# A change to a kernel

A Trainium2 kernel in raw Bass. Each change is traced through the code before it is run; then its result is given, and at the end why.

## The inputs

From the reference program:

~~~python
kernel_name = 'mk_sandwich_d2_jaxref_r8_096dd7'
~~~

The reference program's inputs, by name, type and shape:

~~~text
L0_attn_x: float32 [8, 512, 128]
L0_attn_W_qkv: float32 [128, 384]
L0_attn_ln_gamma: float32 [8]
L0_attn_ln_beta: float32 [8]
L0_attn_W_proj: float32 [128, 128]
L0_attn_b_proj: float32 [128]
L0_ffn_wqkv: float32 [2, 128, 1536]
L0_ffn_q_scale: float32 [2, 64]
L0_ffn_k_scale: float32 [2, 64]
L0_ffn_wo: float32 [2, 512, 128]
L0_ffn_ln_g: float32 [2, 128]
L0_ffn_ln_b: float32 [2, 128]
L0_ffn_w1: float32 [2, 128, 682]
L0_ffn_b1: float32 [2, 682]
L0_ffn_w2: float32 [2, 341, 128]
L0_ffn_b2: float32 [2, 128]
L1_attn_u: float32 [128]
L1_attn_W: float32 [384, 128]
L1_attn_b: float32 [384]
L1_attn_gamma: float32 [128]
L1_attn_beta: float32 [128]
L1_ffn_Wg: float32 [128, 8]
L1_ffn_bg: float32 [8]
L1_ffn_W1: float32 [8, 128, 512]
L1_ffn_b1: float32 [8, 512]
L1_ffn_W2: float32 [8, 512, 128]
L1_ffn_b2: float32 [8, 128]
~~~

## The kernel

This version passes the check below. Parts that the changes do not touch are left out, as marked.

~~~python
from contextlib import ExitStack
import numpy as np
import concourse.bass as bass
from concourse import mybir
F32 = mybir.dt.float32
I32, U32 = mybir.dt.int32, mybir.dt.uint32
BF16 = mybir.dt.bfloat16
ALU = mybir.AluOpType
ACT = mybir.ActivationFunctionType
AX = mybir.AxisListType.X
ds = bass.ds
P = 128
B, T = 8, 512
NT = B * T // P
NB = T // P
WIN = 64
NG = NT // 4
EPS = 1e-5
WH, WD = 16, 8
WP = WH // 2
LH, LD = 8, 64
LP = LH // 2
INNER = LH * LD
# ... lines 24 to 27 left out
E, H, HCH = 8, 512, 4
NEG = -1e30
def pipeline(count, stages):
    for k in range(count + max(lag for _, lag in stages)):
        for stage, lag in stages:
            if 0 <= k - lag < count:
                stage(k - lag)
def window_attention(nc, ps, X, Y, x, w_qkv, ln_gamma, ln_beta, w_proj, b_proj, c_ident):
    with ExitStack() as ctx:
        def sb(name, shape, dt=F32):
            return ctx.enter_context(nc.sbuf_tensor("wa_" + name, shape, dt))
        def sem(name):
            return nc.alloc_semaphore("wa_" + name)
# ... lines 41 to 45 left out
        ident = sb("ident", [P, P])
# ... lines 47 to 54 left out
        qk = sb("qk", [P, 2 * P])
# ... lines 56 to 59 left out
        mx = sb("mx", [P, WH])
        prob = sb("prob", [P, WH, WIN])
        pT = sb("pT", [P, WP, P])
        rden = sb("rden", [P, WH])
        o, oT = sb("o", [P, P]), sb("oT", [P, P])
        y, yn = sb("y", [P, 2, P]), sb("yn", [P, P])
        T_X, T_QK, T_IO, T_Y, T_S = 0, 1, 2, 3, 4
        HH, HP = WH // 2, WP // 2
        XT, OT, YP = slice(2 * P, 3 * P), slice(3 * P, 4 * P), slice(0, P)
        x_in, const_in = sem("x_in"), sem("const_in")
        zeroed, spread_sb, columns = sem("zeroed"), sem("spread_sb"), sem("columns")
# ... lines 71 to 78 left out
        qT_ps, kT_ps, qT_sb, kT_sb, v_sb = sem("qT_ps"), sem("kT_ps"), sem("qT_sb"), sem("kT_sb"), sem("v_sb")
        scored, maxed, shifted, expd = sem("scored"), sem("maxed"), sem("shifted"), sem("expd")
        pT_ps, pT_sb, pv_ps, recip, o_sb = sem("pT_ps"), sem("pT_sb"), sem("pv_ps"), sem("recip"), sem("o_sb")
        oT_ps, oT_sb, proj_ps, y_sb = sem("oT_ps"), sem("oT_sb"), sem("proj_ps"), sem("y_sb")
        yn_sb, added, out = sem("yn_sb"), sem("added"), sem("out")
        N_CONST, N_ZERO = 7, 8
        L_IN, L_XT, L_QKV, L_S, L_P, L_O, L_ADD, L_OUT = 0, 1, 2, 3, 4, 5, 6, 7
# ... lines 86 to 100 left out
        def _(pool):
# ... lines 102 to 128 left out
            def normalize_result(n):
                slot = (n + L_ADD) % 2
# ... lines 131 to 136 left out
            def scale_k(n):
                pool.wait_ge(qk_sb, n + 1)
                pool.wait_ge(kz_sb, n)
                pool.tensor_tensor(kg[:, :].rearrange("p (g d) -> p g d", d=WD),
                                   qk[:, P:2 * P].rearrange("p (g d) -> p g d", d=WD),
                                   gam[:, :].unsqueeze(1).to_broadcast([P, WH, WD]), ALU.mult).then_inc(scaled, 1)
# ... lines 143 to 150 left out
            def next_input(n):
                slot = (n + L_OUT) % 2
                pool.tensor_scalar(Y[:, n + 8, :], X[:, n, :], mv[:, slot, 2, 0:1], rs[:, 2:3],
                                   ALU.subtract, ALU.mult).then_inc(out, 1)
# ... lines 155 to 163 left out
        def _(pe):
            pe.wait_ge(const_in, 16 * N_CONST)
            pe.wait_ge(zeroed, N_ZERO)
            pe.wait_ge(weights, 5)
            def turn_x(n):
                pe.wait_ge(normed, n + 1)
                pe.wait_ge(y_sb, max(0, n - 4))
                pe.wait_ge(oT_sb, max(0, n - 4))
                pe.transpose(ps[:, T_IO, XT], xn[:, n % 2, :], ident[:, :]).then_inc(xT_ps, 1)
            def qkv(n):
                pe.wait_ge(xT_sb, n + 1)
                pe.wait_ge(qT_sb, n)
                pe.matmul(ps[:, T_QK, 0:2 * P], xnT[:, :], wqk[:, :], start=True, stop=True).then_inc(qk_ps, 1)
                pe.wait_ge(v_sb, n)
# ... lines 178 to 183 left out
            def turn_q(n):
                pe.wait_ge(qk_sb, n + 1)
                pe.transpose(ps[:, T_QK, 0:P], qk[:, 0:P], ident[:, :]).then_inc(qT_ps, 1)
            def turn_k(n):
                pe.wait_ge(kz_sb, n + 1)
                pe.wait_ge(pT_sb, 2 * max(0, n - 2) + (1 if n >= 2 else 0))
# ... lines 190 to 192 left out
            def score(n, half):
                pe.wait_ge(qT_sb, n + 1)
                pe.wait_ge(kT_sb, n + 1)
                pe.wait_ge(shifted, max(0, 2 * n - 1 + half))
# ... lines 197 to 206 left out
            def turn_p(n, half):
                pe.wait_ge(expd, 2 * n + 1 + half)
# ... lines 209 to 212 left out
                mm.then_inc(pT_ps, 1)
            def turn_p_0(n):
                pe.wait_ge(kT_sb, min(n + 2, NT))
                turn_p(n, 0)
            def turn_p_1(n):
                pe.wait_ge(o_sb, n)
                turn_p(n, 1)
            def attend(n):
                pe.wait_ge(pT_sb, 2 * n + 2)
                pe.wait_ge(v_sb, n + 1)
# ... lines 223 to 226 left out
                mm.then_inc(pv_ps, 1)
            def turn_o(n):
                pe.wait_ge(o_sb, n + 1)
                pe.wait_ge(y_sb, n)
                pe.wait_ge(v_sb, min(n + 4, NT))
                pe.wait_ge(xT_sb, min(n + 5, NT))
                pe.transpose(ps[:, T_IO, OT], o[:, :], ident[:, :]).then_inc(oT_ps, 1)
            def project(n):
                pe.wait_ge(oT_sb, n + 1)
                pe.matmul(ps[:, T_IO, YP], oT[:, :], wproj[:, :], start=True, stop=True).then_inc(proj_ps, 1)
# ... lines 237 to 239 left out
        def _(act):
            act.preload_act_table_set("natural_log_exp_and_others")
            act.wait_ge(zeroed, N_ZERO)
            act.wait_ge(columns, 2)
            def copy_xT(n):
                act.wait_ge(xT_ps, n + 1)
                act.wait_ge(v_ps, n)
                act.copy(xnT[:, :], ps[:, T_IO, XT]).then_inc(xT_sb, 1)
            def square(n):
                act.wait_ge(qk_ps, n + 1)
                act.wait_ge(varsum, n)
                act.activation(sq[:, :], ps[:, T_QK, 0:2 * P], ACT.Square).then_inc(squared, 1)
            def group_rstd(n):
# ... lines 253 to 256 left out
                act.activation(grs[:, :], gvar[:, :], ACT.Exp, scale=-0.5).then_inc(grstd, 1)
            def copy_v(n):
                act.wait_ge(v_ps, n + 1)
                act.wait_ge(xT_ps, min(n + 2, NT))
                act.wait_ge(pv_ps, max(0, n - 2))
                act.copy(vz[:, n % 3, :, :, :, 0:WD],
                         ps[:, T_IO, 0:2 * P].rearrange("p (w c a d) -> p w c a d", w=2, a=2, d=WD)).then_inc(v_sb, 1)
            def copy_q(n):
# ... lines 265 to 268 left out
            def copy_k(n):
                act.wait_ge(kT_ps, n + 1)
                act.wait_ge(scored, 2 * n)
                act.copy(kT[:, :, :].rearrange("p j k -> p (j k)"), ps[:, T_X, :]).then_inc(kT_sb, 1)
            def exps(n, half):
                act.wait_ge(shifted, 2 * n + 1 + half)
                part = prob[:, HH * half:HH * half + HH, :]
                act.activation(part, part, ACT.Exp).then_inc(expd, 1)
            def exps_0(n):
                exps(n, 0)
            def exps_1(n):
                exps(n, 1)
            def copy_pT(n, half):
                act.wait_ge(pT_ps, 2 * n + 1 + half)
                act.wait_ge(pv_ps, n)
                act.copy(pT[:, HP * half:HP * half + HP, :].rearrange("p c n -> p (c n)"),
                         ps[:, T_Y if half else T_X, :]).then_inc(pT_sb, 1)
            def copy_pT_0(n):
                copy_pT(n, 0)
            def copy_pT_1(n):
                copy_pT(n, 1)
            def copy_oT(n):
                act.wait_ge(oT_ps, n + 1)
                act.wait_ge(proj_ps, n)
                act.copy(oT[:, :], ps[:, T_IO, OT]).then_inc(oT_sb, 1)
# ... lines 294 to 297 left out
        def _(dve):
            dve.wait_ge(zeroed, N_ZERO)
            dve.wait_ge(const_in, 16 * N_CONST)
            for k, (row, column) in enumerate(((gam, gam_col), (bet, bet_col))):
                dve.tensor_tensor(spread[:, k, :].rearrange("p (g d) -> p g d", d=WD),
                                  ident[:, :].rearrange("p (g d) -> p g d", d=WD),
                                  row[:, :].unsqueeze(1).to_broadcast([P, WH, WD]), ALU.mult).then_inc(spread_sb, 1)
# ... lines 305 to 313 left out
            dve.tensor_scalar(wsum[:, :], wsum[:, :], 1.0 / WD, None, ALU.mult).then_inc(weights, 1)
            dve.wait_ge(weights, 4)
            dve.tensor_tensor(wqk[:, :].rearrange("p (g d) -> p g d", d=WD), wg,
                              wsum[:, :].unsqueeze(2).to_broadcast([P, 2 * WH, WD]), ALU.subtract).then_inc(weights, 1)
# ... lines 318 to 350 left out
            def qk_normal(n):
# ... lines 352 to 354 left out
                dve.tensor_tensor(g3(qk), ps[:, T_QK, 0:2 * P].rearrange("p (g d) -> p g d", d=WD),
                                  grs[:, :].unsqueeze(2).to_broadcast([P, 2 * WH, WD]), ALU.mult).then_inc(qk_sb, 1)
# ... lines 357 to 363 left out
            def softmax_shift(n, half):
                dve.wait_ge(maxed, 2 * n + 1 + half)
                dve.wait_ge(pT_ps, max(0, 2 * n - 1 + half))
                dve.tensor_tensor(prob[:, HH * half:HH * half + HH, :].rearrange("p (r j) k -> p r j k", j=4),
                                  scores_of(half), maxima_of(half).unsqueeze(3).to_broadcast([P, 2, 4, WIN]),
                                  ALU.subtract).then_inc(shifted, 1)
# ... lines 370 to 381 left out
            def divide(n):
                res = ps[:, T_Y, 0:WH * (WD + 1)].rearrange("p (h d) -> p h d", d=WD + 1)
                dve.wait_ge(pv_ps, n + 1)
                dve.reciprocal(rden[:, :].unsqueeze(2), res[:, :, WD:WD + 1]).then_inc(recip, 1)
                dve.wait_ge(recip, n + 1)
                dve.wait_ge(oT_ps, n)
                dve.tensor_tensor(o[:, :].rearrange("p (h d) -> p h d", d=WD), res[:, :, 0:WD],
                                  rden[:, :].unsqueeze(2).to_broadcast([P, WH, WD]), ALU.mult).then_inc(o_sb, 1)
            pipeline(NT, [(input_stats, L_IN), (result_stats, L_ADD), (sum_stats, L_OUT), (input_meanvar, L_IN),
                          (result_meanvar, L_ADD), (sum_meanvar, L_OUT), (group_variance, L_QKV), (max_0, L_S),
                          (qk_normal, L_QKV), (shift_0, L_S), (max_1, L_S), (shift_1, L_S), (add_bias, L_O), (divide, L_P)])
def local_transformer(nc, ps, Y, A, w_qkv, q_scale, k_scale, w_o, ln_g, ln_b, w_1, b_1, w_2, b_2,
                      c_ident, c_shift, c_carry, c_masks, c_rot):
    with ExitStack() as ctx:
        def sb(name, shape, dt=F32):
            return ctx.enter_context(nc.sbuf_tensor("lt_" + name, shape, dt))
        def sem(name):
# ... lines 399 to 405 stand in the diff
        wqkv, wo = sb("wqkv", [P, 3 * INNER]), sb("wo", [P, 4, P])
        hT = sb("hT", [P, P])
        sq = sb("sq", [P, 2 * INNER])
        ssum, rn = sb("ssum", [P, 2 * LH]), sb("rn", [P, 2 * LH])
        raw = sb("raw", [P, 2 * INNER])
# ... lines 411 to 438 stand in the diff
        hT_ps, hT_sb, qk_ps, v_ps = sem("hT_ps"), sem("hT_sb"), sem("qk_ps"), sem("v_ps")
        squared, summed, above, logged, rnorm, united = (sem("squared"), sem("summed"), sem("above"),
                                                           sem("logged"), sem("rnorm"), sem("united"))
        cos_done, sin_done, roped, qkT_ps, q_sb, k_sb, v_sb = (sem("cos_done"), sem("sin_done"), sem("roped"),
# ... lines 443 to 456 stand in the diff
            for dst, src in ((ident[:, :], c_ident), (shift[:, :], c_shift), (carry[:, :], c_carry)):
                sp.dma_start(dst, src).then_inc(turn_in, 16)
            sp.dma_start(rot_base[:, :, :], c_rot.rearrange("p (i k) -> p i k", i=NB)).then_inc(const_in, 16)
            half = LD // 2
            def shift_half(l, g):
                m = l * NG + g
                sp.wait_ge(a_sb, l * NT + 4 * g + 4)
                sp.wait_ge(fcen, max(0, m - RING + 1))
                sp.dma_start(older[0:1, m % RING, :, :], A[P - 1:P, 4 * g:4 * g + 4, 64:P]).then_inc(moved[m % RING], 16)
                sp.dma_start(older[1:P, m % RING, :, :], A[0:P - 1, 8 + 4 * g:12 + 4 * g, 64:P])\
                    .then_inc(moved[m % RING], 16)
            for l in range(0, LAYERS):
                sp.wait_ge(a_sb, l * NT)
                one = ds(l, 1)
                sp.dma_start(wqkv[:, :], w_qkv[one, :, :].rearrange("a p n -> (a p) n")).then_inc(qkv_in, 16)
                for i, scale in enumerate((q_scale, k_scale)):
                    row = scale[one, :]
                    sp.dma_start(qk_scale[:, 0, i, :], row.to_broadcast([P, LD])).then_inc(scale_in, 16)
# ... lines 475 to 478 left out
                if l == 0:
                    sp.dma_start(masks[:, :, :], c_masks.rearrange("p (i k) -> p i k", k=P)).then_inc(masks_in, 16)
                sp.dma_start(wo[:, :, :], w_o[one, :, :].rearrange("a (c p) n -> p (a c) n", p=P)).then_inc(attn_w, 16)
                sp.wait_ge(y_sb, l * NG)
                sp.dma_start(w1[:, :], w_1[one, :, :].rearrange("a p n -> (a p) n")).then_inc(ffn_w, 16)
                for c, (at, size) in enumerate(HC):
                    sp.dma_start(w2[0:size, c, :], w_2[one, at:at + size, :].rearrange("a p n -> (a p) n"))\
                        .then_inc(ffn_w, 16)
                    sp.dma_start(b1a[0:size, c:c + 1], b_1[one, at:at + size].rearrange("a p -> p a"))\
                        .then_inc(ffn_w, 16)
                    sp.dma_start(b1g[0:size, c:c + 1], b_1[one, HID + at:HID + at + size].rearrange("a p -> p a"))\
# ... lines 490 to 492 left out
                sp.dma_start(b2[:, :], b_2[one, :].to_broadcast([P, P])).then_inc(ffn_w, 16)
                sp.wait_ge(zeroed, N_ZERO)
                for g in range(NG):
                    shift_half(l, g)
# ... lines 497 to 509 stand in the diff
                pool.wait_ge(rot_ready, l + 1)
                def rotate(n):
                    m = l * NT + n
                    pool.wait_ge(raw_sb, 2 * m + 2)
                    pool.wait_ge(roped, m)
                    u = raw[:, :].rearrange("p (a h d) -> p a h d", a=2, d=LD)
                    t = t_sin[:, :].rearrange("p (a h d) -> p a h d", a=2, d=LD)
                    r = rot[:, n // 8, 1, :, :]
                    for to, frm in ((slice(0, half), slice(half, LD)), (slice(half, LD), slice(0, half))):
                        pool.tensor_tensor(t[:, :, :, to], u[:, :, :, frm],
                                           r[:, :, to].unsqueeze(2).to_broadcast([P, 2, LH, half]), ALU.mult)\
                            .then_inc(sin_done, 1)
                def rope(n):
                    m = l * NT + n
                    pool.wait_ge(cos_done, m + 1)
# ... lines 525 to 531 stand in the diff
                    pool.tensor_tensor(frs[:, :], var[:, :], eps4[:, :], ALU.add).then_inc(feps, 1)
                    pool.wait_ge(feps, m + 1)
                    pool.tensor_tensor(frs[:, :], frs[:, :], power4[:, :], ALU.pow).then_inc(frstd, 1)
                def add_b2(g):
                    m = l * NG + g
                    pool.wait_ge(y_sb, m)
                    pool.tensor_tensor(ab2[:, :, :], A[:, ds(8 + 4 * g, 4), :],
                                       b2[:, :].unsqueeze(1).to_broadcast([P, 4, P]), ALU.add).then_inc(ab2_sb, 1)
                pool.wait_ge(ffn_w, 16 * N_FFN_W * (l + 1))
                pipeline(NG, [(add_b2, 3), (rsqrt, 0)])
        @block.tensor
        def _(pe):
            pe.wait_ge(turn_in, 16 * N_TURN)
            for l in range(0, LAYERS):
# ... lines 546 to 552 stand in the diff
                    pe.matmul(ps[64:128, T_H, 0:2], Y[:, n, 64:128], carry[:, 0:2], start=False, stop=True)\
                        .then_inc(hT_ps, 1)
                def qk(n):
                    m = l * NT + n
                    pe.wait_ge(hT_sb, m + 1)
# ... lines 558 to 562 left out
                    for i in range(2):
                        pe.matmul(ps[:, T_QK + i, :], hT[:, :], wqkv[:, i * INNER:(i + 1) * INNER],
                                  start=True, stop=True).then_inc(qk_ps, 1)
                def values(n):
# ... lines 567 to 573 stand in the diff
                    m = l * NT + n
                    ahead = l * NT + min(n + 1, NT - 1)
                    pe.wait_ge(united, m + 1)
                    pe.wait_ge(raw_sb, 2 * ahead + 2)
                    pe.wait_ge(cos_done, ahead + 1)
                    for c in range(8):
                        mm = pe.transpose(ps[:, T_QK + c // 4, P * (c % 4):P * (c % 4) + P],
                                          t_cos[:, m % 2, P * c:P * c + P], ident[:, :])
                    mm.then_inc(qkT_ps, 1)
# ... lines 583 to 589 stand in the diff
                        pe.matmul(ps[:, T_S + r, :], ident16[:, :], masks16[:, min(i, 1), :],
                                  start=True, stop=False, skip_group_check=True)
                    pe.wait_ge(q_sb, m + 1)
                    pe.wait_ge(k_sb, m + 1)
                    for c in range(LP):
                        for w in range(2):
                            for r in range(2):
                                rows = slice(64 * r, 64 * r + 64)
                                k_own = kT[rows, b, c, :, :, :].rearrange("p a s k -> p (a s) k")
                                at = i % 2
                                keys = k_own[:, at::2, :] if w else k_own[:, at:4 - at:3 - 2 * at, :]
                                mm = pe.matmul(ps[64 * w:64 * w + 64, T_S + r, P * c:P * c + P],
                                               qT[rows, c, 64 * w:64 * w + 64], keys,
                                               start=False, stop=True, skip_group_check=True)
# ... lines 604 to 612 stand in the diff
                def turn_p_1(n):
                    turn_p(n, 1)
                def attend(n):
                    m = l * NT + n
# ... lines 617 to 650 stand in the diff
                    pe.wait_ge(fhn, m + 1)
                    pe.wait_ge(fT_sb, m)
                    for t in range(4):
                        mm = pe.transpose(ps[:, F_T, P * t:P * t + P], hn[:, t, :], ident[:, :])
                    mm.then_inc(fT_ps, 1)
                def f_up(g):
                    m = l * NG + g
                    pe.wait_ge(fT_sb, m + 1)
                    for c, (at, size) in enumerate(HC):
                        pe.wait_ge(hid_sb, 3 * m + (c - 1 if c else 0))
                        for bank, col in ((F_A, at), (F_G, HID + at)):
# ... lines 662 to 675 left out
        def _(act):
            for l in range(0, LAYERS):
                act.preload_act_table_set("natural_log_exp_and_others")
                def copy_hT(n):
# ... lines 680 to 683 left out
                    act.copy(hT[:, :], ps[:, T_H, 0:P]).then_inc(hT_sb, 1)
                def copy_raw(n, i):
# ... lines 686 to 689 left out
                    act.copy(raw[:, i * INNER:(i + 1) * INNER], ps[:, T_QK + i, :]).then_inc(raw_sb, 1)
                def copy_raw_q(n):
                    copy_raw(n, 0)
                def copy_raw_k(n):
                    copy_raw(n, 1)
                def square(n):
# ... lines 696 to 698 left out
                    act.activation(sq[:, :], raw[:, :], ACT.Square).then_inc(squared, 1)
                def rnorms(n):
# ... lines 701 to 705 left out
                    act.activation(rn[:, :], rn[:, :], ACT.Ln, bias=1e-24).then_inc(logged, 1)
                    act.wait_ge(logged, m + 1)
                    act.activation(rn[:, :], rn[:, :], ACT.Exp, scale=-0.5).then_inc(rnorm, 1)
# ... lines 709 to 716 stand in the diff
                    exps(n, 1)
                def copy_pT(n, r):
                    m = l * NT + n
                    act.wait_ge(pT_ps, 2 * m + 1 + r)
                    act.wait_ge(pv_ps, m)
                    act.copy(pT[:, r, :], ps[:, T_S + r, :]).then_inc(pT_sb, 1)
                def copy_pT_0(n):
                    copy_pT(n, 0)
                def copy_pT_1(n):
                    copy_pT(n, 1)
                def heads_of(rows):
                    return ps[rows, T_V, :].rearrange("p (h d) -> p h d", d=LD)
                def copy_v(n):
# ... lines 730 to 744 stand in the diff
                    act.wait_ge(scored, m)
# ... lines 746 to 756 stand in the diff
                    act.wait_ge(summed, (l + 1) * NT)
                    act.wait_ge(fcen, m + 1)
                    act.wait_ge(fvar, m)
                    act.activation(sq[:, 0:4 * P], cen[:, :, :].rearrange("p t d -> p (t d)"), ACT.Square)\
# ... lines 761 to 767 left out
                def f_gelu(g, c):
                    m = l * NG + g
                    for at, size in HC[c:c + 1]:
# ... lines 771 to 785 left out
                act.wait_ge(ffn_w, 16 * N_FFN_W * (l + 1))
                pipeline(NG, [(f_gelu_0, 2), (f_gelu_1, 2), (f_square_next, 0), (f_gelu_2, 2), (f_copy, 1)])
        @block.vector
        def _(dve):
            dve.wait_ge(turn_in, 16 * N_TURN)
            dve.tensor_copy(ident16[:, :], ident[:, :]).then_inc(const16, 1)
            dve.wait_ge(const_in, 16)
            for l in range(0, LAYERS):
                dve.wait_ge(scale_in, 16 * N_SCALE * (l + 1))
                dve.tensor_tensor(rot[:, :, :, :, :].rearrange("p i a b d -> p i (a b d)"), rot_base[:, :, :],
                                  qk_scale[:, :, :, :].rearrange("p a b d -> p (a b d)").unsqueeze(1)
                                  .to_broadcast([P, NB, 4 * LD]), ALU.mult).then_inc(rot_ready, 1)
                dve.wait_ge(rot_ready, l + 1)
                if l == 0:
                    dve.wait_ge(masks_in, 16)
                    dve.tensor_copy(masks16[:, :, :].rearrange("p i (c k) -> p i c k", c=LP),
                                    masks[:, :, :].unsqueeze(2).to_broadcast([P, 2, LP, P])).then_inc(const16, 1)
# ... lines 803 to 808 left out
                def cosines(n):
# ... lines 810 to 813 left out
                    dve.tensor_tensor(t_cos[:, m % 2, :].rearrange("p (a h d) -> p a h d", a=2, d=LD),
                                      ps[:, T_QK:T_QK + 2, :].rearrange("p a (h d) -> p a h d", d=LD),
                                      r.unsqueeze(2).to_broadcast([P, 2, LH, LD]), ALU.mult).then_inc(cos_done, 1)
                def unit_length(n):
# ... lines 818 to 820 left out
                    t = t_cos[:, m % 2, :].rearrange("p (g d) -> p g d", d=LD)
                    dve.tensor_tensor(t, t, rn[:, :].unsqueeze(2).to_broadcast([P, 2 * LH, LD]), ALU.mult)\
                        .then_inc(united, 1)
                def copy_k(n):
# ... lines 825 to 828 left out
                    dve.tensor_copy(kT[:, b, :, :, i % 2, :],
                                    ps[:, T_QK + 1, :].rearrange("p (c a k) -> p c a k", c=LP, a=2)).then_inc(k_sb, 1)
                def softmax_shift(n, r):
                    m = l * NT + n
                    s = ps[:, T_S + r, :].rearrange("p (c k) -> p c k", k=P)
# ... lines 834 to 860 stand in the diff
                    parts = (A[:, 8 + 4 * g:12 + 4 * g, 0:64], older[:, m % RING, :, :])
                    dve.wait_ge(a_sb, l * NT + 4 * g + 4)
                    dve.wait_ge(moved[m % RING], 32 * (m // RING + 1))
# ... lines 864 to 870 left out
                    for h in range(2):
                        op = dve.scalar_tensor_tensor(out=cen[:, :, 64 * h:64 * h + 64],
                                                      in0=mean[:, :].unsqueeze(2).to_broadcast([P, 4, 64]),
# ... lines 874 to 881 left out
                def f_scale(g):
# ... lines 883 to 885 left out
                    dve.scalar_tensor_tensor(out=hn[:, :, :], in0=cen[:, :, :], scalar=float(np.sqrt(P)),
                                             in1=frs[:, :].unsqueeze(2).to_broadcast([P, 4, P]),
                                             op0=ALU.mult, op1=ALU.mult).then_inc(fhn, 1)
                def f_gate(g, c):
                    m = l * NG + g
                    for at, size in HC[c:c + 1]:
                        dve.wait_ge(gelu_sb, 3 * m + c + 1)
                        dve.wait_ge(fy_ps, max(0, m - 1))
                        dve.scalar_tensor_tensor(out=hidden(m, c)[0:size, :], in0=ps[0:size, F_A + c % 2, :],
                                                 scalar=b1a[0:size, c:c + 1], in1=gate[0:size, c % 2, :],
                                                 op0=ALU.add, op1=ALU.mult).then_inc(hid_sb, 1)
# ... lines 897 to 902 left out
                def f_result(g):
# ... lines 904 to 906 left out
                    dve.tensor_tensor(Y[:, ds(8 + 4 * g, 4), :], ps[:, F_Y, :].rearrange("p (t d) -> p t d", d=P),
                                      ab2[:, :, :], ALU.add).then_inc(y_sb, 1)
                def f_first(n):
# ... lines 910 to 916 left out
                def f_variance_next(g):
                    if g:
                        f_variance(g)
# ... lines 920 to 926 stand in the diff
                              (f_gate_2, 2), (f_scale_next, 0)])
            dve.wait_ge(y_sb, LAYERS * NG)
def recurrence_and_experts(nc, ps, X, Y, out_dram, u_in, w_in, b_in, gamma, beta,
                           wg_in, bg_in, w1_in, b1_in, w2_in, b2_in, c_ident, c_centre,
                           c_last, c_notyet, c_steps):
    with ExitStack() as ctx:
        def sb(name, shape, dt=F32):
            return ctx.enter_context(nc.sbuf_tensor("re_" + name, shape, dt))
        def sem(name):
            return nc.alloc_semaphore("re_" + name)
# ... lines 937 to 942 left out
        ident, centre_m, last_m = sb("ident", [P, P]), sb("centre_m", [P, P]), sb("last_m", [P, P])
# ... lines 944 to 959 left out
        mul, add = sb("mul", [P, 2, ROWS, B, 3]), sb("add", [P, 2, ROWS, B, 3])
# ... lines 961 to 964 left out
        lgt, mx, ex, den = sb("lgt", [P, B, E]), sb("mx", [P, B]), sb("ex", [P, B, E]), sb("den", [P, B])
# ... lines 966 to 985 left out
        hid, res = sb("hid", [P, 3, HCH, P]), sb("res", [P, 2, 4, P])
# ... lines 987 to 994 left out
        T_U, T_D, T_X, T_N = 0, 2, 4, 6
        loaded, loaded1, loaded2, zeroed, halved = sem("loaded"), sem("loaded1"), sem("loaded2"), sem("zeroed"), sem("halved")
        new1_ps, new1_sb, wg_ps, wg_sb, wg_all = sem("new1_ps"), sem("new1_sb"), sem("wg_ps"), sem("wg_sb"), sem("wg_all")
        packed1, xg_zeroed, blanked, w2_sb = sem("packed1"), sem("xg_zeroed"), sem("blanked"), sem("w2_sb")
        p_totalled, p_centred, p_squared, p_summed, p_eps, p_rstd, p_normed = (
            sem("p_totalled"), sem("p_centred"), sem("p_squared"), sem("p_summed"), sem("p_eps"), sem("p_rstd"),
            sem("p_normed"))
# ... lines 1002 to 1013 left out
        xTs_ps, xTs_sb, lgt_ps, maxed, lshift, expd, denned, recip, probs = (
            sem("xTs_ps"), sem("xTs_sb"), sem("lgt_ps"), sem("maxed"), sem("lshift"), sem("expd"),
            sem("denned"), sem("recip"), sem("probs"))
# ... lines 1017 to 1029 left out
        N_LOADS, N_ZERO = 8, 13
# ... lines 1031 to 1034 left out
        def plan(last):
            if last:
                at = {"turn": 0, "square0": 6, "var0": 8, "rs0": 10, "scale0": 14, "add": 15, "square1": 16, "var1": 18,
# ... lines 1038 to 1043 left out
            else:
                at = {"turn": 0, "square0": 12, "var0": 14, "rs0": 16, "scale0": 22, "add": 24, "square1": 26, "var1": 28,
# ... lines 1046 to 1056 left out
        WHEN = [plan(i == NB - 1) for i in range(NB)]
        for i in range(NB):
            at = WHEN[i]
# ... lines 1060 to 1090 left out
        def _(sp):
            sp.dma_start(ident[:, :], c_ident).then_inc(loaded, 16)
            sp.dma_start(w[:, :], w_in).then_inc(loaded, 16)
            for dst, src in ((u, u_in), (g, gamma), (b, beta), (bc, b_in[0:P]), (bz, b_in[P:2 * P]),
                             (br, b_in[2 * P:3 * P])):
                sp.dma_start(dst[:, :], src.unsqueeze(1)).then_inc(loaded, 16)
# ... lines 1097 to 1102 left out
            sp.dma_start(steps[:, :], c_steps.to_broadcast([P, N_STEPS])).then_inc(loaded2, 16)
# ... lines 1104 to 1107 left out
            sp.dma_start(wg_t[P - 1:P, :], bg_in.unsqueeze(0)).then_inc(wg_all, 16)
            sp.wait_ge(zeroed, N_ZERO)
# ... lines 1110 to 1156 left out
        def _(pool):
# ... lines 1158 to 1170 left out
            pool.wait_ge(zeroed, N_ZERO)
# ... lines 1172 to 1179 left out
            def x_rsqrt(n, h):
                pool.wait_ge(p_normed, GB * n + h + 1)
# ... lines 1182 to 1249 left out
        def _(pe):
            pe.wait_ge(loaded, 16 * N_LOADS)
            def turn_x(n, h):
                pe.wait_ge(x_normed, GB * n + h + 1)
                pe.wait_ge(pselT_sb, max(0, n - 1))
                at = bank(n, h, T_N + h)
# ... lines 1256 to 1346 left out
            def count(i):
                pe.wait_ge(summed_up, i + 1)
                at = T_N + 1
# ... lines 1350 to 1551 left out
        def _(dve):
# ... lines 1553 to 1568 left out
            def part(c, of, n):
# ... lines 1570 to 1882 left out
def sandwich_kernel(nc, L0_attn_x, L0_attn_W_qkv, L0_attn_ln_gamma, L0_attn_ln_beta, L0_attn_W_proj, L0_attn_b_proj,
# ... lines 1884 to 1888 left out
    with ExitStack() as ctx:
        X = ctx.enter_context(nc.sbuf_tensor("X", [P, NT, P], F32))
        Y = ctx.enter_context(nc.sbuf_tensor("Y", [P, NT + 8, P], F32))
        ps = ctx.enter_context(nc.psum_tensor("ps", [P, 8, 512], F32))
# ... lines 1893 to 1895 left out
        with nc.cleanup_on_exit(), nc.sbuf_tensor("A", [P, NT + 8, P], F32) as A:
# ... lines 1897 to 1903 left out
def shape_constants():
    f = np.float32
    ident = np.eye(P, dtype=f)
# ... lines 1907 to 1918 left out
    masks = np.stack([np.where(window, np.concatenate([prev, own], 1), np.concatenate([own, before], 1))
# ... lines 1920 to 1933 left out
    before = np.tril(np.ones((E, E), f), -1)
# ... lines 1935 to 1976 left out
~~~

## The check

Each version is built for the chip and then run in the instruction-level simulator with its race detector on. The run must end, and the outputs must be finite and agree with the reference within bounds. A version can fail by a data race, a semaphore race, a deadlock, NaN or inf, wrong values, a read of memory that it has not written, or a refusal by the build. The simulator fills memory that was never written with NaN and refuses most reads of bytes that still belong to an earlier tile.

## Change 1, to the kernel above

~~~diff
--- before.py
+++ after.py
@@ -399,7 +399,6 @@
             return nc.alloc_semaphore("lt_" + name)
         ident, shift, carry = sb("ident", [P, P]), sb("shift", [P, P]), sb("carry", [P, P])
         ident16 = sb("ident16", [P, P], BF16)
-        masks = sb("masks", [P, 2, P])
         masks16 = sb("masks16", [P, 2, LP * P], BF16)
         rot_base, rot = sb("rot_base", [P, NB, 4 * LD]), sb("rot", [P, NB, 2, 2, LD])
         qk_scale = sb("qk_scale", [P, 2, 2, LD])
@@ -411,28 +410,30 @@
         t_cos, t_sin = sb("t_cos", [P, 2, 2 * INNER]), sb("t_sin", [P, 2 * INNER])
         qT = sb("qT", [P, LP, P])
         kT = sb("kT", [P, 8, LP, 2, 2, WIN])
-        v = sb("v", [P, 3, LH, LD + 1])
-        v_pair = sb("v_pair", [P, 16, LH, LD + 1])
+        v = sb("v", [P, 4, LH, LD])
+        v_pair = sb("v_pair", [P, 16, LH, LD])
         mx = sb("mx", [P, 2, LP])
-        prob, pT = sb("prob", [P, 2, LP, P]), sb("pT", [P, 2, LP * P])
-        rden = sb("rden", [P, LH])
-        o, oT = sb("o", [P, INNER]), sb("oT", [P, INNER])
+        prob, pT = sb("prob", [P, 2, 2, LP, P]), sb("pT", [P, 2, LP * P])
+        den, rden = sb("den", [P, 2, 2, LP]), sb("rden", [P, 2, 2, LP])
+        oT = sb("oT", [P, INNER])
         w1, w2 = sb("w1", [P, 2 * HID]), sb("w2", [P, 3, P])
         b1a, b1g = sb("b1a", [P, 3]), sb("b1g", [P, 3])
         lg, lb, b2 = sb("lg", [P, 1]), sb("lb", [P, 1]), sb("b2", [P, P])
         mean, var, eps4, power4 = sb("mean", [P, 4]), sb("var", [P, 4]), sb("eps4", [P, 4]), sb("power4", [P, 4])
         frs = sb("frs", [P, 4])
-        cen, hn = sb("cen", [P, 4, P]), sb("hn", [P, 4, P])
+        cen = sb("cen", [P, 4, P])
+        hn = raw[:, 4 * P:8 * P].rearrange("p (t d) -> p t d", d=P)
+        masks = cen[:, 0:2, :]
         fT = raw[:, 0:4 * P]
         older = sb("older", [P, RING, 4, 64])
         halves = sb("halves", [P, 2, 4])
         gate, hid = sb("gate", [P, 2, 4 * P]), sb("hid", [P, 3, 4 * P])
         ab2 = sb("ab2", [P, 4, P])
-        T_H, T_QK, T_V, T_S, T_O = 0, 1, 3, 4, 6
+        T_H, T_QK, T_V, T_S, T_O, T_W = 0, 1, 3, 4, 6, 7
         F_T, F_A, F_G, F_Y = 1, 2, 4, 6
         moved = [sem(f"moved{n}") for n in range(RING)]
         def hidden(m, c):
-            return (prob[:, c, :, :].rearrange("p c k -> p (c k)") if c < 2 else pT[:, 0, :]) if m % 2 else hid[:, c, :]
+            return (prob[:, 0, c, :, :].rearrange("p c k -> p (c k)") if c < 2 else pT[:, 0, :]) if m % 2 else hid[:, c, :]
         zeroed, turn_in, const_in, const16 = sem("zeroed"), sem("turn_in"), sem("const_in"), sem("const16")
         qkv_in, scale_in, masks_in = sem("qkv_in"), sem("scale_in"), sem("masks_in")
         attn_w, ffn_w, rot_ready = sem("attn_w"), sem("ffn_w"), sem("rot_ready")
@@ -443,14 +444,14 @@
                                                                sem("qkT_ps"), sem("q_sb"), sem("k_sb"), sem("v_sb"))
         raw_sb = sem("raw_sb")
         scored, maxed, shifted, expd = sem("scored"), sem("maxed"), sem("shifted"), sem("expd")
-        pT_ps, pT_sb, pv_ps, recip, o_sb = sem("pT_ps"), sem("pT_sb"), sem("pv_ps"), sem("recip"), sem("o_sb")
-        oT_ps, oT_sb, wo_ps, a_sb = sem("oT_ps"), sem("oT_sb"), sem("wo_ps"), sem("a_sb")
+        pT_ps, pT_sb, pv_ps, recip, p_normed = sem("pT_ps"), sem("pT_sb"), sem("pv_ps"), sem("recip"), sem("p_normed")
+        oT_sb, wo_ps, a_sb = sem("oT_sb"), sem("wo_ps"), sem("a_sb")
         fsummed, fmean, fcen, fsqd, fvar, feps, frstd, fhn, fT_ps, fT_sb = (
             sem("fsummed"), sem("fmean"), sem("fcen"), sem("fsqd"), sem("fvar"), sem("feps"),
             sem("frstd"), sem("fhn"), sem("fT_ps"), sem("fT_sb"))
         fa_ps, gelu_sb, hid_sb, fy_ps, ab2_sb, y_sb = (sem("fa_ps"), sem("gelu_sb"), sem("hid_sb"), sem("fy_ps"),
                                                        sem("ab2_sb"), sem("y_sb"))
-        N_TURN, N_SCALE, N_FFN_W, N_ZERO = 3, 6, 13, 7
+        N_TURN, N_SCALE, N_FFN_W, N_ZERO = 3, 6, 13, 5
         block = ctx.enter_context(nc.Block())
         @block.sync
         def _(sp):
@@ -497,13 +498,11 @@
         @block.gpsimd
         def _(pool):
             pool.memset(A[:, 0:8, :], 0.0).then_inc(zeroed, 1)
-            pool.memset(v[:, :, :, LD:LD + 1], 1.0).then_inc(zeroed, 1)
-            pool.memset(v_pair[:, :, :, LD:LD + 1], 1.0).then_inc(zeroed, 1)
             pool.memset(eps4[:, :], EPS * P).then_inc(zeroed, 1)
             pool.memset(power4[:, :], -0.5).then_inc(zeroed, 1)
             pool.memset(kT[:, :, :, :, 1, :], 0.0).then_inc(zeroed, 1)
             pool.wait_ge(zeroed, N_ZERO - 1)
-            pool.memset(v_pair[64:128, 0:8, :, 0:LD], 0.0).then_inc(zeroed, 1)
+            pool.memset(v_pair[64:128, 0:8, :, :], 0.0).then_inc(zeroed, 1)
             pool.wait_ge(zeroed, N_ZERO)
             half = LD // 2
             for l in range(LAYERS):
@@ -525,7 +524,17 @@
                     pool.wait_ge(sin_done, 2 * m + 2)
                     t = t_cos[:, m % 2, :]
                     pool.tensor_tensor(t, t, t_sin[:, :], ALU.add).then_inc(roped, 1)
-                pipeline(NT, [(rotate, 0), (rope, 0)])
+                def norm_probs(n, r):
+                    m = l * NT + n
+                    pool.wait_ge(recip, 2 * m + 1 + r)
+                    part = prob[:, m % 2, r, :, :]
+                    pool.tensor_tensor(part, part, rden[:, m % 2, r, :].unsqueeze(2).to_broadcast([P, LP, P]), ALU.mult)\
+                        .then_inc(p_normed, 1)
+                def norm_probs_0(n):
+                    norm_probs(n, 0)
+                def norm_probs_1(n):
+                    norm_probs(n, 1)
+                pipeline(NT, [(rotate, 0), (norm_probs_0, 2), (rope, 0), (norm_probs_1, 2)])
                 def rsqrt(g):
                     m = l * NG + g
                     pool.wait_ge(fvar, m + 1)
@@ -546,7 +555,6 @@
                 pe.wait_ge(y_sb, l * NG)
                 def shift_h(n):
                     m = l * NT + n
-                    pe.wait_ge(a_sb, max(l * NT, m - 3))
                     pe.wait_ge(hT_sb, m)
                     pe.matmul(ps[0:64, T_H, 0:P], Y[:, n + 8, 0:64], ident[:, :], start=True, stop=True)
                     pe.matmul(ps[64:128, T_H, 0:P], Y[:, n + 8, 64:128], shift[:, :], start=True, stop=False)
@@ -567,7 +575,6 @@
                     m = l * NT + n
                     pe.wait_ge(hT_sb, m + 1)
                     pe.wait_ge(v_sb, 3 * m)
-                    pe.wait_ge(oT_sb, max(l * NT, m - 2))
                     pe.matmul(ps[:, T_V, :], hT[:, :], wqkv[:, 2 * INNER:3 * INNER], start=True, stop=True)\
                         .then_inc(v_ps, 1)
                 def turn_qk(n):
@@ -583,7 +590,8 @@
                 def score(n):
                     m = l * NT + n
                     i, b = n // 8, n % 8
-                    pe.wait_ge(pT_sb, 2 * m)
+                    pe.wait_ge(pT_sb, 2 * (l * NT if n < 2 else m - 1))
+                    pe.wait_ge(shifted, 2 * m)
                     pe.wait_ge(const16, 2)
                     pe.wait_ge(zeroed, N_ZERO)
                     for r in range(2):
@@ -604,9 +612,10 @@
                     mm.then_inc(scored, 1)
                 def turn_p(n, r):
                     m = l * NT + n
-                    pe.wait_ge(expd, 2 * m + 1 + r)
+                    pe.wait_ge(p_normed, 2 * m + 1 + r)
+                    pe.wait_ge(shifted, 2 * (l * NT + min(n + 1, NT - 1)) + 1 + r)
                     for c in range(LP):
-                        mm = pe.transpose(ps[:, T_S + r, P * c:P * c + P], prob[:, r, c, :], ident[:, :])
+                        mm = pe.transpose(ps[:, T_S + r, P * c:P * c + P], prob[:, m % 2, r, c, :], ident[:, :])
                     mm.then_inc(pT_ps, 1)
                 def turn_p_0(n):
                     turn_p(n, 0)
@@ -617,34 +626,26 @@
                     slot = n // 8 % 2 * 8 + n % 8
                     pe.wait_ge(pT_sb, 2 * m + 2)
                     pe.wait_ge(v_sb, 3 * m + 3)
-                    pe.wait_ge(o_sb, m)
+                    pe.wait_ge(oT_sb, m)
                     for c in range(LP):
-                        for r in range(2):
-                            for w in range(2):
-                                rhs = v[:, m % 3, 2 * c + r, :] if w else v_pair[:, slot, 2 * c + r, :]
-                                mm = pe.matmul(ps[64 * w:64 * w + 64, T_O + r, 65 * c:65 * c + 65],
-                                               pT[:, r, P * c + WIN * w:P * c + WIN * w + WIN], rhs,
+                        for w in range(2):
+                            for r in range(2):
+                                values_ = v[:, m % 4, 2 * c + r, :] if w else v_pair[:, slot, 2 * c + r, :]
+                                at = P * c + WIN * w
+                                mm = pe.matmul(ps[64 * r:64 * r + 64, T_O, at:at + WIN], values_, pT[:, r, at:at + WIN],
                                                start=True, stop=True)
                     mm.then_inc(pv_ps, 1)
-                def turn_o(n):
-                    m = l * NT + n
-                    pe.wait_ge(o_sb, m + 1)
-                    pe.wait_ge(v_sb, 3 * (l * NT + min(n + 2, NT - 1)) + 3)
-                    for c in range(4):
-                        mm = pe.transpose(ps[:, T_V, P * c:P * c + P], o[:, P * c:P * c + P], ident[:, :])
-                    mm.then_inc(oT_ps, 1)
                 def project(n):
                     m = l * NT + n
-                    pe.wait_ge(hT_sb, l * NT + min(n + 4, NT))
                     pe.wait_ge(a_sb, m)
                     pe.wait_ge(oT_sb, m + 1)
                     pe.wait_ge(attn_w, 16 * (l + 1))
                     for c in range(4):
-                        mm = pe.matmul(ps[:, T_H, 2 * P:3 * P], oT[:, P * c:P * c + P], wo[:, c, :],
+                        mm = pe.matmul(ps[:, T_W, 0:P], oT[:, P * c:P * c + P], wo[:, c, :],
                                        start=(c == 0), stop=(c == 3))
                     mm.then_inc(wo_ps, 1)
-                pipeline(NT, [(qk, 1), (turn_p_0, 3), (turn_p_1, 3), (values, 1), (attend, 3), (turn_qk, 2),
-                              (shift_h, 0), (turn_o, 3), (score, 2), (project, 3)])
+                pipeline(NT, [(qk, 1), (turn_p_0, 4), (turn_p_1, 4), (values, 1), (attend, 4), (turn_qk, 2),
+                              (shift_h, 0), (score, 2), (project, 4)])
                 pe.wait_ge(ffn_w, 16 * N_FFN_W * (l + 1))
                 def f_turn(g):
                     m = l * NG + g
@@ -709,8 +710,10 @@
                 def exps(n, r):
                     m = l * NT + n
                     act.wait_ge(shifted, 2 * m + 1 + r)
-                    part = prob[:, r, :, :]
-                    act.activation(part, part, ACT.Exp).then_inc(expd, 1)
+                    for c in range(LP):
+                        part = prob[:, m % 2, r, c, :]
+                        op = act.activation(part, part, ACT.Exp, accum_out=den[:, m % 2, r, c:c + 1])
+                    op.then_inc(expd, 1)
                 def exps_0(n):
                     exps(n, 0)
                 def exps_1(n):
@@ -730,15 +733,15 @@
                     m = l * NT + n
                     act.wait_ge(v_ps, m + 1)
                     act.wait_ge(zeroed, N_ZERO)
-                    act.wait_ge(pv_ps, max(0, m - 2))
-                    act.copy(v[:, m % 3, :, 0:LD], heads_of(slice(0, P))).then_inc(v_sb, 1)
+                    act.wait_ge(pv_ps, max(0, m - 3))
+                    act.copy(v[:, m % 4, :, :], heads_of(slice(0, P))).then_inc(v_sb, 1)
                 def pair_v(n):
                     m = l * NT + n
                     i, b = n // 8, n % 8
                     act.wait_ge(v_ps, m + 1)
                     act.wait_ge(pv_ps, max(0, m - 7))
-                    act.copy(v_pair[0:64, i % 2 * 8 + b, :, 0:LD], heads_of(slice(0, 64))).then_inc(v_sb, 1)
-                    act.copy(v_pair[64:128, (i + 1) % 2 * 8 + b, :, 0:LD], heads_of(slice(64, P))).then_inc(v_sb, 1)
+                    act.copy(v_pair[0:64, i % 2 * 8 + b, :, :], heads_of(slice(0, 64))).then_inc(v_sb, 1)
+                    act.copy(v_pair[64:128, (i + 1) % 2 * 8 + b, :, :], heads_of(slice(64, P))).then_inc(v_sb, 1)
                 def copy_q(n):
                     m = l * NT + n
                     act.wait_ge(qkT_ps, m + 1)
@@ -746,11 +749,11 @@
                     act.copy(qT[:, :, :].rearrange("p c k -> p (c k)"), ps[:, T_QK, :]).then_inc(q_sb, 1)
                 def copy_oT(n):
                     m = l * NT + n
-                    act.wait_ge(oT_ps, m + 1)
+                    act.wait_ge(pv_ps, m + 1)
                     act.wait_ge(wo_ps, m)
-                    act.copy(oT[:, :], ps[:, T_V, :]).then_inc(oT_sb, 1)
-                pipeline(NT, [(copy_raw_q, 1), (exps_1, 3), (copy_raw_k, 1), (copy_pT_0, 3), (copy_pT_1, 3), (copy_v, 1),
-                              (pair_v, 1), (square, 1), (copy_q, 2), (copy_hT, 0), (copy_oT, 3), (rnorms, 1),
+                    act.copy(oT[:, :], ps[:, T_O, :]).then_inc(oT_sb, 1)
+                pipeline(NT, [(copy_raw_q, 1), (exps_1, 3), (copy_raw_k, 1), (copy_pT_0, 4), (copy_pT_1, 4), (copy_v, 1),
+                              (pair_v, 1), (square, 1), (copy_q, 2), (copy_hT, 0), (copy_oT, 4), (rnorms, 1),
                               (exps_0, 2)])
                 def f_square(g):
                     m = l * NG + g
@@ -834,27 +837,23 @@
                     dve.wait_ge(scored, m + 1)
                     dve.tensor_reduce(mx[:, r, :], s, AX, ALU.max).then_inc(maxed, 1)
                     dve.wait_ge(maxed, 2 * m + 1 + r)
-                    dve.wait_ge(pT_ps, 2 * m if r else max(0, 2 * m - 1))
-                    dve.tensor_tensor(prob[:, r, :, :], s, mx[:, r, :].unsqueeze(2).to_broadcast([P, LP, P]),
+                    dve.wait_ge(pT_ps, max(0, 2 * m - 3 + r))
+                    dve.tensor_tensor(prob[:, m % 2, r, :, :], s, mx[:, r, :].unsqueeze(2).to_broadcast([P, LP, P]),
                                       ALU.subtract).then_inc(shifted, 1)
                 def softmax_shift_0(n):
                     softmax_shift(n, 0)
                 def softmax_shift_1(n):
                     softmax_shift(n, 1)
-                def divide(n):
-                    m = l * NT + n
-                    out = ps[:, T_O:T_O + 2, 0:4 * (LD + 1)].rearrange("p a (c d) -> p a c d", d=LD + 1)
-                    r = rden[:, :].rearrange("p (a c) -> p a c", a=2)
-                    dve.wait_ge(pv_ps, m + 1)
-                    dve.reciprocal(r.unsqueeze(3), out[:, :, :, LD:LD + 1]).then_inc(recip, 1)
-                    dve.wait_ge(recip, m + 1)
-                    dve.wait_ge(oT_ps, m)
-                    dve.tensor_tensor(o[:, :].rearrange("p (c a d) -> p a c d", a=2, d=LD), out[:, :, :, 0:LD],
-                                      r.unsqueeze(3).to_broadcast([P, 2, 4, LD]), ALU.mult).then_inc(o_sb, 1)
+                def reciprocals(n):
+                    m = l * NT + n
+                    for r in range(2):
+                        dve.wait_ge(expd, 2 * m + 1 + r)
+                        dve.wait_ge(p_normed, max(0, 2 * m - 3 + r))
+                        dve.reciprocal(rden[:, m % 2, r, :], den[:, m % 2, r, :]).then_inc(recip, 1)
                 def residual(n):
                     m = l * NT + n
                     dve.wait_ge(wo_ps, m + 1)
-                    dve.tensor_tensor(A[:, n + 8, :], ps[:, T_H, 2 * P:3 * P], Y[:, n + 8, :], ALU.add)\
+                    dve.tensor_tensor(A[:, n + 8, :], ps[:, T_W, 0:P], Y[:, n + 8, :], ALU.add)\
                         .then_inc(a_sb, 1)
                 def f_centre(g):
                     m = l * NG + g
@@ -920,7 +919,7 @@
                 def f_scale_next(g):
                     if g:
                         f_scale(g)
-                pipeline(NT, [(f_first, 4), (residual, 4), (unit_length, 2), (cosines, 1), (divide, 3), (copy_k, 2),
+                pipeline(NT, [(residual, 5), (f_first, 4), (unit_length, 2), (cosines, 1), (reciprocals, 3), (copy_k, 2),
                               (norm_squares, 1), (softmax_shift_0, 2), (softmax_shift_1, 2)])
                 dve.wait_ge(ffn_w, 16 * N_FFN_W * (l + 1))
                 pipeline(NG, [(f_gate_0, 2), (f_centre_next, 0), (f_gate_1, 2), (f_variance_next, 0), (f_result, 3),
~~~

### Trace

1. Hunks in order.
- Storage: `masks` becomes `cen[:, 0:2, :]` and `hn` becomes `raw[:, 4P:8P]`. `v` gets 4 slots. The ones column leaves `v` and `v_pair`. `prob` gets 2 slots. `den` and `rden` are per slot, `o` goes, `T_W` = bank 7, and `hidden` uses `prob[:, 0, c]`.
- Semaphores: `p_normed` is added; `o_sb` and `oT_ps` go; N_ZERO goes from 7 to 5.
- Pool: two memsets go and `norm_probs` arrives.
- PE: waits leave `shift_h`, `values` and `project`; `score`, `turn_p` and `attend` are rewritten; `turn_o` goes; lags move from 3 to 4.
- ACT: `exps` is split with `accum_out`; v slots and `copy_oT` change.
- DVE: the shift wait changes, `reciprocals` replaces `divide`, and `residual` moves to lag 5.

2. `zeroed` count: A, eps4, power4 and kT make 4 = `N_ZERO - 1`, and the v_pair memset makes 5 = N_ZERO. The removed ones columns have no reader left, since `attend` now takes 64 columns and the sum comes from `den`. Closed.

3. Space: v +1952, v_pair −512, prob +4096, den and rden +96, o −2048, hn −2048, masks −1024. Net growth is 512 bytes. RING and HID are left out, so the exact total cannot be formed. The visible buffers come near the 208 KiB that the Trainium skill's SBUF page gives as usable, so a small risk stays open.

4. Does the `masks` alias get overwritten too early? The DMA fills it at l = 0, and DVE waits `masks_in` and copies it to masks16 before its pipeline. `f_centre` writes `cen` only after `a_sb` 4. That follows `score`, which waits `const16` 2, the copy's own increment. The DMA happens only when l == 0. Closed.

5. Does `hn` collide with raw's k half? `f_scale(0)` may be called from `f_first`, whose body is left out. `frs` comes from Pool `rsqrt(0)`, issued after `rotate(NT-1)`, raw's last Pool read. Its `fvar` needs ACT `f_square`, issued after the attention pipeline and waiting `summed` at `(l + 1) * NT`, hence after `square(NT-1)`. Any `hn` value that uses `frs` follows both. In the next layer PE waits `y_sb` before producing new raw input. fT keeps columns 0:512, which are disjoint. Closed as far as printed.

6. Score banks 4 and 5. PE at trip k runs qk(k-1), turn_p(k-4), values(k-1), attend(k-4), turn_qk(k-2), shift_h(k), score(k-2), project(k-4).
- k=2: score(0). k=3: score(1) waits `shifted` 2.
- k=4: turn_p(0,r) waits `shifted` 2·1+1+r, so score(1) has been read out of bank 4+r. score(2) waits `pT_sb` 2, so copy_pT(0) is done, and `shifted` 4.
- k=20: turn_p(16) waits shifted(17), and score(18) waits `pT_sb` 34, tiles to 16.
- End: turn_p(30) and turn_p(31) both wait shifted(31); attend(30) waited `pT_sb` 62 between them.
No access pair is open here.

7. Prob slots. shift(m,r) waits `pT_ps` 2m−3+r, which is exactly turn_p(m−2,r). exps waits shifted, reciprocals waits expd, norm_probs waits recip, and turn_p waits p_normed; each has count 2m+1+r.
- rden: the write waits `p_normed` 2m−3+r, the reader two tiles back.
- den: exps(m) follows shifted(m), which follows turn_p(m−2), p_normed and recip. The old reader is done.
- The four ACT instructions carry one increment, on the last. The Trainium skill states that ScalarE's queue is strict FIFO and that an accumulator output sums along the free dim, giving one sum per head c.

8. Do the queues lock? Take DVE trip k.
- residual(k-5) needs project(k-5), at the end of PE trip k-1.
- unit_length(k-2) needs rope at Pool trip k-2. That sits behind norm_probs_0(k-4), whose recip is at DVE trip k-1. norm_probs_1(k-4) follows with the same recip trip.
- reciprocals(k-3) needs exps_1(k-3), second in ACT trip k, and shift(k-3) at DVE trip k-1.
- ACT's preceding copy_raw_q(k-1) needs qk(k-1), first on PE.
- shift(k-2) needs turn_p(k-4), which needs p_normed(k-4) and shift(k-3), both earlier.
- copy_v(k-1) waits `pv_ps` m−3 = k−4, attend through tile k−5, PE trip k-1. values(k-1) precedes attend(k-4), so ACT can run copy_v after copy_pT(k-4).
Every edge points backwards. At the end, residual(31) at k=36 needs project(31), which waits `a_sb` 31, given by residual(30) at k=35. f_first(31) at k=35 may hold `f_square` behind copy_oT(31). That needs project(30) and hence residual(29), which came earlier. The new order residual(k-5), f_first(k-4) leaves each f_first(n) after residual(n−1) and before residual(n), as the old order did. No cycle.

9. Removed waits. `shift_h` loses its `a_sb` wait and `project` its `hT_sb` wait, because bank 0 now holds only hT and project uses bank 7. project(m) waits `a_sb` m before overwriting what residual reads. `values` loses its `oT_sb` wait, because within the attention pipeline bank 3 is now read only by the three v copies covered by `v_sb` 3m. Bank 6: attend waits `oT_sb` m and copy_oT waits `pv_ps` m+1. FFN bank 6 is written after project(31), which waited `oT_sb` 32. Closed.

10. v slots: m%4 was last read at m−4, and `pv_ps` m−3 covers it. v_pair's upper half was last read at m−8, and `pv_ps` m−7 covers it. `hidden` for odd m writes prob slot 0 after gelu, which follows PE's up matmuls, behind all turn_p reads; pT[:, 0] is likewise behind attend.

11. Arithmetic: values_[128,64] transposed times pT[128,64] gives [64 d, 64 queries] at partitions 64r, columns 128c+64w. Thus oT row 64r+d in chunk c is inner index (2c+r)·64+d, which matches wo's `(c p)`. Each matmul is a whole group with start and stop, so cleared bits harm nothing. Normalizing prob before the product is the same division. Pool touches only SBUF in `norm_probs`, shape [P,4,128] with rden broadcast. Legal.

12. Weighing: the riskiest new access is turn_p writing bank 4+r while the next tile's scores may still be there; `pe.wait_ge(shifted, 2 * (l * NT + min(n + 1, NT - 1)) + 1 + r)` closes it. The unseen space total and the unseen body of `f_first` remain the residual doubt. The forecast is a pass.

Verdict before the run: it passes the check (chance of passing: 82 in 100).

### Result

The version passed the check.

## Why change 1 passed

A near version failed with a data race:

~~~text
RaceCondition: Serialization hazard (Pool instruction with Q7 core 4 writing SBUF partitions 64-79 then Pool instruction with Q7 core 0 writing SBUF partitions 64-79): the earlier instruction is Pool instruction #288 and engine Pool is only synchronized with Pool instructions through #284 when the current instruction issues; two Q7 cores both reading, or both writing, the same 16 SBUF partitions at the same time can corrupt data and hang the Pool engine (seen on trn2 hardware). Make the Pool engine wait for the earlier instruction's completion before it issues the current one.
Earlier instruction:
[cut]
~~~

From that version to this one:

~~~diff
--- before.py
+++ after.py
@@ -502,4 +502,5 @@
             pool.memset(power4[:, :], -0.5).then_inc(zeroed, 1)
             pool.memset(kT[:, :, :, :, 1, :], 0.0).then_inc(zeroed, 1)
+            pool.wait_ge(zeroed, N_ZERO - 1)
             pool.memset(v_pair[64:128, 0:8, :, :], 0.0).then_inc(zeroed, 1)
             pool.wait_ge(zeroed, N_ZERO)
~~~

The place most exposed was the Pool start-up. `pool.memset(kT[:, :, :, :, 1, :], 0.0)` starts at partition 0, so its core 4 writes partitions 64-79. `pool.memset(v_pair[64:128, 0:8, :, :], 0.0)` starts at partition 64, so its core 0 writes those same partitions. The destinations differ, yet two Q7 cores share the 16 partitions.

The near version differs only by lacking `pool.wait_ge(zeroed, N_ZERO - 1)` there. Its message names exactly that: core 4, then core 0, both writing 64-79, with Pool synchronized through #284 and the earlier instruction at #288. The part of it printed here shows no operands; the earlier one is likely the kT memset.

The deciding rule, that with two cores writing one block of 16 partitions Pool must wait for the earlier instruction's completion, comes from the message. The Trainium skill's GPSIMD page supplies the ground: consecutive Pool instructions are no barrier between cores.

The change removes two memsets and lowers `N_ZERO` from 7 to 5. The wait is now for 4, and exactly four increments precede it: A, eps4, power4, kT. All must complete first. `pool.wait_ge(zeroed, N_ZERO)` then separates the v_pair memset from later Pool work, where the new `norm_probs` starts at partition 0.

The trace in hindsight. The forecast was right. Step 2 counted correctly: four increments make `N_ZERO - 1` = 4 and the v_pair memset makes 5. It used the count only to settle the total; it never asked why a wait precedes a memset starting at partition 64, so the Q7-core hazard was left out. Steps 6 to 10 carry the new PSUM, slot and queue orders, and their waits recount correctly.

Step 3 left the space total open, its net of 512 bytes recounting correctly; step 5, and step 8 on `f_first`, leaned on left-out lines. The pass settles these for the check: the build had room, and the run ended without a reported race. It settles nothing about the chip.

To carry over. When a change adds, removes or recounts Pool instructions near one whose operand starts at a nonzero partition, count Q7 cores from each operand's start, and check that a wait covering every earlier increment separates instructions whose different cores write the same 16 partitions, even in different buffers.
